# A change to a kernel

A Trainium2 kernel in Tile. Each change is traced through the code before it is run; then its result is given, and at the end why.

## The inputs

From the reference program:

~~~python
kernel_name = 'mk_decoder_preln_d1_seqx_r4_0c82c5'
~~~

The reference program's inputs, by name, type and shape:

~~~text
x: float32 [16, 128, 256]
ctx_1024: float32 [16, 128, 256]
mask_1x1xSxS2_bk0: bool [1, 1, 128, 128]
L0_attn_W_Q: float32 [16, 64, 256]
L0_attn_b_Q: float32 [16, 64]
L0_attn_W_K: float32 [16, 64, 256]
L0_attn_b_K: float32 [16, 64]
L0_attn_W_V: float32 [16, 64, 256]
L0_attn_b_V: float32 [16, 64]
L0_attn_W_O: float32 [16, 256, 64]
L0_attn_b_O: float32 [256]
L0_xattn_Wq: float32 [256, 256]
L0_xattn_bq: float32 [256]
L0_xattn_Wk: float32 [256, 256]
L0_xattn_bk: float32 [256]
L0_xattn_Wv: float32 [256, 256]
L0_xattn_bv: float32 [256]
L0_xattn_Wo: float32 [256, 256]
L0_xattn_bo: float32 [256]
L0_ffn_gate_w: float32 [8, 256]
L0_ffn_gate_b: float32 [8]
L0_ffn_rms_w: float32 [8]
L0_ffn_w1: float32 [8, 256, 512]
L0_ffn_b1: float32 [8, 512]
L0_ffn_w2: float32 [8, 512, 256]
L0_ffn_b2: float32 [8, 256]
~~~

## The kernel

This version passes the check below. Parts that the changes do not touch are left out, as marked.

~~~python
import heapq
import itertools
import math
from contextlib import ExitStack
import concourse.bass as bass
import concourse.tile as tile
from concourse import mybir
from concourse.masks import make_identity
from concourse._compat import with_exitstack
F32 = mybir.dt.float32
U8 = mybir.dt.uint8
I32 = mybir.dt.int32
AF = mybir.ActivationFunctionType
ALU = mybir.AluOpType
AX = mybir.AxisListType
P = 128
B, T, D = 16, 128, 256
NT = B * T
KD = D // P
H1, DH1 = 16, 64
HD1 = H1 * DH1
C1 = HD1 // P
H2, DH2 = 16, 16
C2 = 2
VW = 272
E, F = 8, 512
NF = E * F // P
GB = 2
NG = B // GB
GT = GB * T
NP = NF // 2
MT = 512
HT = MT // 2
LN_EPS = 1e-5
RMS_EPS = 2.0 ** -23
GATE_EPS = 1e-6
MASKED = -1e9
BQ1, BK1, BV1 = 0, 8, 16
BQ2, BK2, BV2 = 24, 28, 32
B1, B2 = 34, 66
NCOL = 82
BO1, BO2, GTB, RMS = 0, 256, 512, 520
NROW = 528
SLOT = 28.2
DUE = dict(
    S0=0.0, S1=1.0, max0=1.2, LNx=2.0, cvr=2.22, max1=2.34, LNxc=2.42, ex0a=2.72, T2b1=3.09,
    T2b2=3.53, T2b1e=3.72, q0=3.96, cvre=4.09, T2b2e=4.32, ex0b=4.44, r0a=4.92, mul0a=5.2,
    T2a1=5.7, ex1a=5.81, q0e=5.9, T2a2=6.14, r0b=6.5, k0=6.57, T2a1e=6.63, mul0b=6.78, ex1b=7.19,
    T2a2e=7.23, r1a=7.83, mul1a=8.11, CQ=8.31, ke0=8.56, r1b=8.76, mul1b=9.13, v0=9.18, q2T=9.38,
    xn1=10.44, T1a1=10.9, ab1=11.04, ve0=11.1, T1a2=11.34, T1a1e=11.54, T1b1=11.77, T1a2e=12.14,
    T1b2=12.21, LN1=12.64, T1b1e=12.74, LN1c=13.06, CS=13.08, T1b2e=13.34, msk0=14.23, SVa=14.25,
    SVb=15.15, atT0=15.42, msk1=16.02, CV=16.15, q1=17.2, atT1=17.21, at2T=17.81, cmax0=18.15,
    LN3=18.94, SO=19.16, q1e=19.29, LN3c=19.36, cex0a=19.66, cmax1=19.89, cex0b=21.03,
    cr0a=21.36, cmul0a=22.23, cex1a=22.4, cr0b=22.6, CO=22.61, xsSO=22.81, bn=23.22,
    cmul0b=23.25, v1=23.47, xsCO=23.72, cex1b=23.78, cr1a=24.06, bn3=24.19, cmul1a=24.34,
    root=24.79, k1=25.19, ve1=25.39, ke1=27.13, cr1b=27.14, ck=27.19, xn=27.27,
    cmul1b=27.42, xn3=27.77, cke=28.26, ab2=28.44, early0=6.65, early1=6.7, early=7.9,
    cross=13.9, st0=14.3, st1=14.8, st2=15.6, st3=16.2, st4=17.4, st5=17.9, st6=18.4, st7=18.9,
    st8=20.0, st9=20.5, st10=21.0, st11=21.5, late=31.7,
)
FIRST_DUE = dict(
    fk0=-11.4, fq0=-9.5, fk0e=-9.4, fq0e=-7.7, fk1=-7.2, norm1=-7.0, S0=-5.4, fk1e=-5.3, fq1=-4.4,
    max0=-4.0, ex0a=-2.7, fLN=-2.65, fq1e=-2.6, fv0=-2.3, fLNc=-1.4, r0a=-1.32, ex0b=-1.3,
    mul0a=-1.2, S1=-0.6, fv0e=0.1, r0b=0.15, mul0b=0.2, max1=0.4, fv1=0.41, ex1a=1.65, fv1e=3.0,
    r1a=3.1, mul1a=3.2, ex1b=3.6, cvre=5.0, r1b=5.1, mul1b=5.2, fab0=5.5, fab1=6.5,
)
PRE_STEPS = ("q0", "k0", "v0", "q1", "v1", "k1")
LATE_STATS = tuple(f"st{n}" for n in range(B - 4))
# ... lines 69 to 89 left out
):
# ... lines 91 to 102 left out
    const = ctx.enter_context(tc.tile_pool(name="const", bufs=1))
    small = ctx.enter_context(tc.tile_pool(name="small", bufs=6))
# ... lines 105 to 107 left out
    wx_p = both.enter_context(tc.tile_pool(name="w_cross", bufs=1))
    work = both.enter_context(tc.tile_pool(name="work", bufs=2))
    ps_mm = both.enter_context(
        tc.tile_pool(name="ps_mm", bufs=4, space=bass.MemoryType.PSUM, side="right")
    )
    ps_sc = scores.enter_context(tc.tile_pool(name="ps_sc", bufs=2, space=bass.MemoryType.PSUM))
    keep = ctx.enter_context(tc.tile_pool(name="keep", bufs=1, side="right"))
    we1 = ctx.enter_context(tc.tile_pool(name="w_experts1", bufs=1, side="right"))
    wp = alone.enter_context(tc.tile_pool(name="w_self", bufs=1, side="right"))
    ap = alone.enter_context(tc.tile_pool(name="a_self", bufs=2, side="right"))
    def psum_sc(name):
        return ps_sc.tile([P, 2, 512], F32, tag="sc", name=name)
    def psum_mm(name):
        return ps_mm.tile([P, 512], F32, tag="mm", name=name)
    ident = const.tile([P, P], F32, tag="ident", name="ident")
    make_identity(nc, ident)
    zeros = work.tile([P, T], F32, tag="xnT2", name="zeros")
    nc.vector.memset(zeros, 0.0)
    mm = psum_mm("mm_0")
    for n in range(11):
        nc.tensor.matmul(mm[:, :T], zeros, zeros, start=True, stop=True)
    xs = const.tile([P, B, D], F32, tag="xs", name="xs")
    wq = keep.tile([P, KD, HD1], F32, tag="k0", name="wq")
    wk = keep.tile([P, KD, HD1], F32, tag="k1", name="wk")
    wv = keep.tile([P, KD, HD1], F32, tag="k2", name="wv")
    wo = wp.tile([P, C1, D], F32, tag="wo", name="wo")
    colv = const.tile([P, NCOL], F32, tag="colv", name="colv")
    rowv = const.tile([P, NROW], F32, tag="rowv", name="rowv")
    msk = const.tile([P, T], U8, tag="msk", name="msk")
    def load_tokens(b0, n=2):
        nc.sync.dma_start(
            out=xs[:, b0 : b0 + n, :], in_=x[b0 : b0 + n].rearrange("b t d -> t b d")
        )
# ... lines 141 to 152 left out
    bqk2 = const.tile([P, 2, C2], F32, tag="bqk2", name="bqk2")
    for n, c0 in enumerate((BQ2, BK2)):
# ... lines 155 to 163 left out
    def context(g):
        c = work.tile([P, KD, GT], F32, tag="ctx", name=f"ctx{g}")
        nc.sync.dma_start(out=c, in_=ctxT[g])
        return c
    contexts = {0: context(0)}
    wx = wx_p.tile([P, 2, KD, D], F32, tag="wx", name="wx")
    wx_vo = wx_p.tile([P, 2, KD, D], F32, tag="wx_vo", name="wx_vo")
# ... lines 171 to 179 left out
    wgt = const.tile([P, KD, 32], F32, tag="wgt", name="wgt")
    nc.gpsimd.memset(wgt, 0.0)
    nc.sync.dma_start(out=wgt[:, :, :E], in_=wg)
    for b0 in range(4, B, 4):
# ... lines 184 to 186 left out
    QN = 4
    w1q, w2q = [None] * QN, [None] * QN
    def load_w1(i, pool):
        w = pool.tile([P, KD, E * F // QN], F32, tag=f"w1_{i}", name=f"w1_{i}")
        nc.sync.dma_start(out=w, in_=w1[:, :, i * E * F // QN : (i + 1) * E * F // QN])
        w1q[i] = w.rearrange("p k (q i c) -> p i k q c", i=2, c=P)
    def load_w2(i, pool):
        w = pool.tile([P, NF // QN, D], F32, tag=f"w2_{i}", name=f"w2_{i}")
        nc.sync.dma_start(out=w, in_=w2[:, NF // QN * i : NF // QN * (i + 1), :])
        w2q[i] = w.rearrange("p (q j) (i c) -> p i j q c", j=2, c=P)
    for i in range(2):
        load_w1(i, we1)
    bk1 = const.tile([P, C1], F32, tag="bk1", name="bk1")
    xnT = const.tile([P, KD, NT], F32, tag="xnT", name="xnT")
    lg = const.tile([P, B, E], F32, tag="lg", name="lg")
    gn = const.tile([P, B], F32, tag="gn", name="gn")
    b2 = const.tile([P, KD], F32, tag="b2", name="b2")
    def col(c, n=1):
        return colv[:, c : c + n]
    def urgent():
        return tc.high_priority()
    events = []
    now = [None]
    def at(name, f, *a):
        if now[0] is None:
            f(*a)
        else:
            heapq.heappush(events, (when(name), next(count), now[0], f, a))
    def due(name, f, *a):
        if now[0] is None:
            with urgent():
                f(*a)
        else:
            at(name, f, *a)
    def when(name):
        s = now[0]
        return s * SLOT + (FIRST_DUE[name] if s == 0 and name in FIRST_DUE else DUE[name])
    count = itertools.count()
    def run_slots(n):
        for s in range(n):
            now[0] = s
            slot(s)
        while events:
            _, _, now[0], f, a = heapq.heappop(events)
            f(*a)
        now[0] = None
    def inverse_root(v, n):
        y = small.tile([P, n], F32, tag=f"root{n}", name="root", bufs=6)
        t = small.tile([P, n], F32, tag=f"root_t{n}", name="root_t", bufs=2)
# ... lines 236 to 250 left out
    def variances(n):
        return small.tile([P, n, 2], F32, tag=f"mv{n}", name="mv")
    def statistics(mv, b):
        st = small.tile([P, 6], F32, tag="st", name="st")
        nc.vector.bn_stats(st, xs[:, b, :])
        nc.vector.bn_aggr(mv, st)
    def inverse_deviations(mv, bs):
        n = len(bs)
        v = small.tile([P, n], F32, tag=f"var{n}", name="var")
        nc.vector.tensor_scalar_add(v, mv[:, :, 1], LN_EPS)
        r = inverse_root(v, n)
        return {b: (mv[:, i, 0:1], r[:, i : i + 1]) for i, b in enumerate(bs)}
    def deviations(bs):
        mv = variances(len(bs))
        for i, b in enumerate(bs):
            statistics(mv[:, i, :], b)
        return inverse_deviations(mv, bs)
    def normalize(b, mean, r):
        xn = work.tile([P, D], F32, tag="xn", name="xn", bufs=6)
        nc.vector.tensor_scalar(xn, xs[:, b, :], mean, r, ALU.subtract, ALU.mult)
        return xn
    def transpose_tokens(xns, dst, name, copy=nc.scalar.copy):
        n = len(xns)
        tr = psum_mm("tr_x")[:, : KD * n * T].rearrange("p (k i t) -> p k i t", k=KD, i=n)
        for i, xn in enumerate(xns):
            for k in range(KD):
                nc.tensor.transpose(tr[:, k, i, :], xn[:, k * P : (k + 1) * P], ident)
        due(name, copy, dst, tr)
    def add_bias(b, r0):
        nc.gpsimd.tensor_add(xs[:, b, :], xs[:, b, :], rowv[:, r0 : r0 + D])
    def softmax(sc, x, h):
        w = {}
        def largest():
            w["pr"] = work.tile([P, 8, T], F32, tag=f"{x}pr", name=f"{x}pr")
            w["nmax"] = small.tile([P, 8], F32, tag="nmax", name="nmax")
            nc.vector.tensor_reduce(w["nmax"], sc, AX.X, ALU.max, negate=True)
        def exponentials(n):
            sums = w["sums", n] = small.tile([P, 4], F32, tag="sums", name="sums", bufs=8)
            for j in range(4):
                i = 4 * n + j
                nc.scalar.activation(
                    w["pr"][:, i, :],
                    sc[:, i, :],
                    AF.Exp,
                    bias=w["nmax"][:, i : i + 1],
                    scale=1.0,
                    accum_out=sums[:, j : j + 1],
                )
        def inverted(n):
            w["rinv", n] = small.tile([P, 4], F32, tag="rinv", name="rinv", bufs=8)
            nc.vector.reciprocal(w["rinv", n], w["sums", n])
        def normalized(n):
            four = w["pr"][:, 4 * n : 4 * n + 4]
            nc.gpsimd.tensor_tensor(
                four, four, w["rinv", n].unsqueeze(2).broadcast_to([P, 4, T]), ALU.mult
            )
# ... lines 307 to 312 left out
    def transposed(w, prT, n, name):
        tr = psum_mm("tr_p").rearrange("p (j t) -> p j t", j=4)
        for j in range(4):
            nc.tensor.transpose(tr[:, j, :], w["pr"][:, 4 * n + j, :], ident)
        due(name, nc.vector.tensor_copy, prT[:, 4 * n : 4 * n + 4, :], tr)
    entry = {}
    def self_norm(b):
        entry["xn1", b] = normalize(b, *first[b])
    def self_norm_transposed(b, name="LN1c"):
        xnT1 = ap.tile([P, KD, 1, T], F32, tag="xnT1", name="xnT1")
        transpose_tokens([entry.pop(("xn1", b))], xnT1, name)
        entry["xnT1", b] = xnT1
    def project(b, w, n, tag):
        mm = psum_mm("mm_qk").rearrange("p (c t) -> p c t", c=4)
        if n == 0:
            entry[tag, b] = ap.tile([P, C1, T], F32, tag=tag, name=tag)
        xnT1 = entry["xnT1", b]
        for i in range(4):
            c = 4 * n + i
            for k in range(KD):
                nc.tensor.matmul(
                    mm[:, i, :],
                    w[:, k, c * P : (c + 1) * P],
                    xnT1[:, k, 0, :],
                    start=(k == 0),
                    stop=(k == KD - 1),
                )
        return entry[tag, b], mm
    def queries(b, n, name="q{}e"):
        qT, mm = project(b, wq, n, "qT")
        due(
            name.format(n),
            nc.vector.tensor_tensor,
            qT[:, 4 * n : 4 * n + 4, :],
            mm,
            col(BQ1 + 4 * n, 4).unsqueeze(2).broadcast_to([P, 4, T]),
            ALU.add,
        )
    def keys(b, n, name="ke{}"):
        kT, mm = project(b, wk, n, "kT")
        def out():
            for i in range(4):
                c = 4 * n + i
                nc.scalar.activation(
                    kT[:, c, :], mm[:, i, :], AF.Identity,
                    bias=bk1[:, c : c + 1], scale=DH1 ** -0.5,
                )
        due(name.format(n), out)
    def values(b, n, name="ve{}"):
        mm = psum_mm("mm_v")
        if n == 0:
            entry["v", b] = ap.tile([P, HD1], F32, tag="v", name="v")
        f = slice(n * 512, (n + 1) * 512)
        for k in range(KD):
            nc.tensor.matmul(
                mm,
                entry["xnT1", b][:, k, 0, :],
                wv[:, k, f],
                start=(k == 0),
                stop=(k == KD - 1),
            )
        due(name.format(n), nc.scalar.copy, entry["v", b][:, f], mm)
    def self_scores(b, half):
        qT, kT = entry["qT", b], entry["kT", b]
        sc = psum_sc("sc1")
        for c in range(4):
            for j in range(2):
                r = slice(j * DH1, (j + 1) * DH1)
                nc.tensor.matmul(
                    sc[:, j, c * T : (c + 1) * T],
                    qT[r, 4 * half + c, :],
                    kT[r, 4 * half + c, :],
                    start=True,
                    stop=True,
                )
        entry["pr", b, half] = softmax(sc.rearrange("p j (c t) -> p (j c) t", c=4), "", half)
    def self_transposed(b, half, n):
        if n == 0:
            entry["prT", b, half] = work.tile([P, 8, T], F32, tag="prT", name="prT")
        transposed(entry["pr", b, half], entry["prT", b, half], n, f"T1{'ab'[half]}{n + 1}e")
    def self_values(b, half):
        if half == 0:
            entry["atT", b] = work.tile([P, C1, T], F32, tag="atT", name="atT")
        v, atT, prT = entry["v", b], entry["atT", b], entry["prT", b, half]
# ... lines 397 to 415 left out
    def self_output(b):
        atT = entry.pop(("atT", b))
        mm = psum_mm("mm_o")
        for c in range(C1):
            nc.tensor.matmul(
                mm[:, :D], atT[:, c, :], wo[:, c, :], start=(c == 0), stop=(c == C1 - 1)
            )
        due("xsSO", nc.vector.tensor_tensor, xs[:, b, :], mm[:, :D], xs[:, b, :], ALU.add)
    def cross_norm(b):
        xnT2 = work.tile([P, KD, 1, T], F32, tag="xnT2", name="xnT2")
        transpose_tokens([entry.pop(("xn", b))], xnT2, "LNxc")
        entry["xnT2", b] = xnT2
    def cross_keys(b):
        kT = work.tile([P, C2, 2, T], F32, tag="k2T", name="k2T")
        g, i = b // GB, b % GB
        mm = psum_mm("mm_k2")[:, : C2 * T].rearrange("p (m t) -> p m t", m=C2)
# ... lines 432 to 440 left out
        def out():
            for m in range(C2):
                for e in range(2):
                    nc.scalar.activation(
                        kT[:, m, e, :],
                        mm[:, m, :],
                        AF.Identity,
                        bias=bkp[:, e, m : m + 1],
                        scale=par[:, e : e + 1],
                    )
# ... lines 451 to 456 left out
        mm = psum_mm("mm_v2")
# ... lines 458 to 473 left out
    def cross_queries(b):
        xnT2 = entry.pop(("xnT2", b))
        qT = work.tile([P, C2, T], F32, tag="q2T", name="q2T")
        mm = psum_mm("mm_q2")[:, : C2 * T].rearrange("p (m t) -> p m t", m=C2)
# ... lines 478 to 493 left out
        qT, kT = entry.pop(("q2T", b)), entry.pop(("k2T", b))
# ... lines 495 to 509 left out
    def cross_softmax(b):
        for h, sc in enumerate(entry.pop(("sc2", b))):
            sc = sc.rearrange("p r (c t) -> p (r c) t", c=4)
            at(
                f"msk{h}",
                nc.vector.copy_predicated,
                sc,
                hidden_keys.unsqueeze(1).broadcast_to([P, 8, T]),
                masked.unsqueeze(2).broadcast_to([P, 8, T]),
            )
            entry["cpr", b, h] = softmax(sc, "c", h)
    def cross_transposed(b, half, n):
        if n == 0:
            entry["cprT", b, half] = work.tile([P, 8, T], F32, tag="cprT", name="cprT")
        transposed(entry["cpr", b, half], entry["cprT", b, half], n, f"T2{'ab'[half]}{n + 1}e")
    def cross_values(b):
        v = v2s[b // GB % 2]
        prT = [entry.pop(("cprT", b, n)) for n in range(2)]
# ... lines 528 to 540 left out
        atT = work.tile([P, C2, T], F32, tag="at2T", name="at2T")
# ... lines 542 to 547 left out
    def cross_output(b):
        atT = entry.pop(("at2T", b))
        mm = psum_mm("mm_o2")
        for k in range(KD):
            nc.tensor.matmul(
                mm[:, :D], atT[:, k, :], wx_vo[:, 1, k, :], start=(k == 0), stop=(k == KD - 1)
            )
        due("xsCO", nc.vector.tensor_tensor, xs[:, b, :], mm[:, :D], xs[:, b, :], ALU.add)
    def normalize_outputs(b1, b2):
        bs = [b for b in (b1, b2) if b is not None]
        w = {}
        def stats(i):
            if not w:
                w["mv"] = variances(len(bs))
            statistics(w["mv"][:, i, :], bs[i])
        def roots():
            w["found"] = inverse_deviations(w["mv"], bs)
        def normal(key, b):
            entry[key, b] = normalize(b, *w["found"][b])
# ... lines 567 to 574 left out
        if b2 is not None:
            at("xn3", normal, "xn3", b2)
    def expert_norm(b, copy=nc.scalar.copy):
        transpose_tokens(
            [entry.pop(("xn3", b))],
            xnT[:, :, b * T : (b + 1) * T].rearrange("p k (i t) -> p k i t", i=1),
            "LN3c",
            copy,
        )
    def gate_logits():
        mm = ps_h.tile([P, MT], F32, tag="hb", name="mm_g")
# ... lines 586 to 595 left out
        lgT = yp.tile([P, MT], F32, tag="yT", name="lgT")
        nc.scalar.copy(lgT, mm)
        return lgT
    def gate_transposed(lgT):
        tr = ps_h.tile([P, 4, P], F32, tag="hb", name="tr_g")
        for i in range(4):
            nc.tensor.transpose(tr[:, i, :], lgT[:, i * T : (i + 1) * T], ident)
        nc.vector.tensor_tensor(
            lg.rearrange("p (r i) e -> p i r e", i=4),
            tr.rearrange("p i (r w) -> p i r w", w=32)[:, :, :, :E],
            rowv[:, GTB : GTB + E].unsqueeze(1).unsqueeze(1).broadcast_to([P, 4, 4, E]),
            ALU.add,
        )
    def gates():
        def each(t):
            return t.unsqueeze(2).broadcast_to([P, B, E])
        sq = small.tile([P, B, E], F32, tag="sq", name="sq", bufs=1)
        nc.vector.tensor_mul(sq, lg, lg)
        ms = small.tile([P, B], F32, tag="ms", name="ms", bufs=1)
# ... lines 615 to 621 left out
        gmax = small.tile([P, B], F32, tag="gmax", name="gmax", bufs=1)
# ... lines 623 to 629 left out
        gsum = small.tile([P, B], F32, tag="gsum", name="gsum", bufs=1)
        nc.vector.tensor_reduce(gsum, lg, AX.X, ALU.add)
        nc.vector.reciprocal(gn, gsum)
        ge = small.tile([P, B], F32, tag="ge", name="ge", bufs=1)
# ... lines 634 to 636 left out
    PRE = 8
    pre = {}
    def pre_hidden(n, copy, name=None):
        p, i = n // 2, n % 2
        if n % 4 == 0:
            two = keep.tile([P, 2, 2, MT], F32, tag=f"k{(n // 4 + 3) % 4}", name="pre")
            pre[p], pre[p + 1] = two[:, 0], two[:, 1]
        mm = psum_mm("mm_h")
# ... lines 645 to 653 left out
    def slot(s):
        for half in range(2):
# ... lines 656 to 670 left out
        if s >= 2:
            at("CV", cross_values, s - 2)
            at("CO", cross_output, s - 2)
        if s >= 3:
            at("LN3", expert_norm, s - 3)
        if s + 2 < B:
            at("xn1", self_norm, s + 2)
            at("ab1", add_bias, s + 2, BO1)
            at("LN1", self_norm_transposed, s + 2)
        if s + 1 < B:
            for n in range(2):
                at(f"q{n}", queries, s + 1, n)
                at(f"k{n}", keys, s + 1, n)
                at(f"v{n}", values, s + 1, n)
        else:
            for n, name in enumerate(PRE_STEPS):
                copy = nc.vector.tensor_copy if name[0] == "q" else nc.scalar.copy
                out = f"q{name[1]}e" if name[0] == "q" else f"{name[0]}e{name[1]}"
                at(name, pre_hidden, n, copy, out)
        if s == 0:
            for n in range(2):
                at(f"fk{n}", keys, 0, n, "fk{}e")
                at(f"fq{n}", queries, 0, n, "fq{}e")
                at(f"fv{n}", values, 0, n, "fv{}e")
                at(f"fab{n}", add_bias, n, BO1)
            def second():
                first.update(deviations([1]))
                self_norm(1)
            at("norm1", second)
            at("fLN", self_norm_transposed, 1, "fLNc")
            mv2 = variances(2)
            for i in range(2):
                at(f"early{i}", statistics, mv2[:, i, :], 2 + i)
            at("early", lambda: first.update(inverse_deviations(mv2, [2, 3])))
            at("cross", for_cross)
            mv = variances(B - 4)
            for i, name in enumerate(LATE_STATS):
                at(name, statistics, mv[:, i, :], 4 + i)
            def rest():
                first.update(inverse_deviations(mv, list(range(4, B))))
            at("late", rest)
    v2s = []
    for i in range(2):
        v2 = wx_p.tile([P, GB, 2 * VW], F32, tag=f"v2_{i}", name=f"v2_{i}")
        nc.gpsimd.memset(v2, 0.0)
        v2s.append(v2)
    first = deviations([0])
    self_norm(0)
    self_norm_transposed(0)
    nc.vector.tensor_scalar_mul(bk1, colv[:, BK1 : BK1 + C1], DH1 ** -0.5)
    hidden_keys = const.tile([P, T], U8, tag="hidden_keys", name="hidden_keys")
    masked = const.tile([P, 1], F32, tag="masked", name="masked")
    par = const.tile([P, 2], F32, tag="par", name="par")
    bkp = const.tile([P, 2, C2], F32, tag="bkp", name="bkp")
# ... lines 725 to 740 left out
    we = ctx.enter_context(
        tc.tile_pool(name="w_experts", bufs=1, side="right", reuse_waits="tile")
# ... lines 743 to 747 left out
    ORDER = (2, 3, 4, 8, 1, 7, 5, 6)
    def sums():
        return [ps_y.tile([P, 2, HT], F32, tag=f"y{n}", name=f"y{n}") for n in range(4)], set()
    def cleared(bank, begun):
        new = bank not in begun
        begun.add(bank)
        return new
    def hidden_late(p):
        for i in range(2):
            h = pre[p][:, i]
            nc.scalar.activation(h, h, AF.Gelu, bias=col(B1 + 2 * p + i))
    def summed_plain(k, p, sums):
        ys, begun = sums
        for j in range(2):
            nc.tensor.matmul(
                ys[k].rearrange("p n t -> p (n t)"),
                w2q[p // (NP // QN)][:, k, j, p % (NP // QN)],
                pre[p][:, j],
                start=cleared(k, begun),
                stop=False,
                skip_group_check=True,
            )
    with tc.manual_schedule(
        engines={mybir.EngineType.PE, mybir.EngineType.Activation}
    ):
# ... lines 773 to 801 left out
        ps_y = ctx.enter_context(
            tc.tile_pool(name="ps_y", bufs=1, space=bass.MemoryType.PSUM, reuse_waits="tile")
        )
        ys = sums()
        def late(p):
            hidden_late(p)
            for k in range(KD):
                summed_plain(k, p, ys)
# ... lines 810 to 824 left out
    we2 = ctx.enter_context(
        tc.tile_pool(name="w_experts2", bufs=1, side="right", reuse_waits="tile")
    )
    load_w2(QN - 1, we2)
    cp = ctx.enter_context(tc.tile_pool(name="w_sums", bufs=1, reuse_waits="tile"))
    hp = ctx.enter_context(tc.tile_pool(name="hidden", bufs=2, reuse_waits="tile"))
    rp = ctx.enter_context(tc.tile_pool(name="right", bufs=2, reuse_waits="tile"))
    yp = ctx.enter_context(tc.tile_pool(name="y", bufs=1, reuse_waits="tile"))
    ps_h = ctx.enter_context(
        tc.tile_pool(name="ps_h", bufs=1, space=bass.MemoryType.PSUM, reuse_waits="tile")
    )
    def combined(w, pool, name):
        a = [[w[:, i, j] for j in range(2)] for i in range(2)]
        more = pool.tile([P, 3, NP // QN, P], F32, tag=name, name=name)
        s1, s2, s4 = (more[:, n] for n in range(3))
        nc.vector.tensor_add(s1, a[1][0], a[1][1])
        nc.vector.tensor_sub(s2, s1, a[0][0])
        nc.vector.tensor_sub(s4, a[0][1], s2)
        nc.vector.tensor_sub(a[1][0], a[0][0], a[1][0])
        return [a[0][0], a[0][1], s4, a[1][1], s1, s2, a[1][0]]
    def right(t, b11, b12, b21, b22):
        t1, t2, t3, t4 = (t[:, n] for n in range(4))
        nc.vector.tensor_sub(t1, b12, b11)
        nc.vector.tensor_sub(t3, b22, b12)
        nc.vector.tensor_sub(t2, b22, t1)
        nc.vector.tensor_sub(t4, b21, t2)
        return [b11, b21, b22, t4, t1, t2, t3]
    def token_factors(m):
        t = rp.tile([P, 4, HT], F32, tag="xt", name="xt")
        x4 = [[xnT[:, k, m * MT + n * HT : m * MT + (n + 1) * HT] for n in range(2)] for k in range(2)]
        return right(t, x4[0][0], x4[0][1], x4[1][0], x4[1][1])
    def product(out, left, rights, n, p, **flags):
        q = NP // QN
        nc.tensor.matmul(out, left[p // q][n - 1][:, p % q], rights[n - 1], **flags)
    def hidden_first(p, xr):
        a, b, e, f = (
            ps_h.tile([P, MT], F32, tag=f"h{n}", name=f"h{n}")[:, :HT] for n in "abef"
# ... lines 862 to 867 left out
        u = hp.tile([P, 4, HT], F32, tag="u", name="u")
# ... lines 869 to 873 left out
    def hidden_last(p, xr, first):
        a, e, f, u = first
        add = dict(start=False, stop=True, skip_group_check=True)
# ... lines 877 to 879 left out
        h = hp.tile([P, 2, 2, HT], F32, tag="h", name="h")
        c = hp.tile([P, 2, HT], F32, tag="c", name="c")
# ... lines 882 to 887 left out
        t = hp.tile([P, 4, HT], F32, tag="t", name="t")
        return right(t, h[:, 0, 0], h[:, 0, 1], h[:, 1, 0], h[:, 1, 1])
    def summed(ns, p, hr, sums):
        ys, begun = sums
        for n in ns:
            i = ORDER.index(n)
            product(
                ys[i // 2][:, i % 2], left2, hr, n, p,
                start=cleared(i // 2, begun), stop=(p == NP - 1), skip_group_check=True,
            )
    def emptied(sums, plain):
        y0, y1, y2, y3 = sums[0]
        yT = yp.tile([P, KD, MT], F32, tag="yT", name="yT")
        u = rp.tile([P, 4, HT], F32, tag="xt", name="yu")
# ... lines 902 to 913 left out
        def plus(y, other):
            nc.vector.tensor_add(y, y, other)
# ... lines 916 to 929 left out
    def summed_last(p, hr, sums):
        ys = {n: sums[0][i // 2][:, i % 2] for i, n in enumerate(ORDER)}
        yT = yp.tile([P, KD, MT], F32, tag="yT", name="yT")
        u = hp.tile([P, 4, HT], F32, tag="u", name="yu")
        def plus(out, k, y, other):
            nc.vector.scalar_tensor_tensor(out, y, b2[:, k : k + 1], other, ALU.add, ALU.add)
        def completed(*ns):
            summed(ns, p, hr, sums)
# ... lines 938 to 952 left out
    def finished(m, yT):
        def rest(i, bank):
            tr = ps_h.tile([P, 4, P], F32, tag=bank, name="tr_y")
            for j in range(2):
                for k in range(KD):
                    t0 = (2 * i + j) * P
                    nc.tensor.transpose(tr[:, 2 * j + k, :], yT[:, k, t0 : t0 + P], ident)
            ot = rp.tile([P, 2, D], F32, tag="ot", name="ot")
            b0 = m * (MT // P) + 2 * i
            for j in range(2):
                nc.vector.scalar_tensor_tensor(
                    ot[:, j, :],
                    tr[:, 2 * j : 2 * j + 2, :].rearrange("p k t -> p (k t)"),
                    gn[:, b0 + j : b0 + j + 1],
                    xs[:, b0 + j, :],
                    ALU.mult,
                    ALU.add,
                )
            nc.sync.dma_start(out=out[b0 : b0 + 2].rearrange("b t d -> t b d"), in_=ot)
        return rest
    left1, left2 = [None] * QN, [None] * QN
    def combine(i):
        pools = ((keep, f"k{2 * i}"), (keep, f"k{2 * i + 1}")) if i < 2 else (
            (cp, f"w1c_{i}"), (cp, f"w2c_{i}")
        )
        left1[i] = combined(w1q[i], *pools[0])
        left2[i] = combined(w2q[i], *pools[1])
    def experts():
        nonlocal ys
        rest = out = None
        xr = token_factors(0)
        combine(2)
        combine(3)
        for p in range(5, PRE - 1):
            for k in range(KD):
                summed_plain(k, p, ys)
        before = None
        for m in range(NT // MT):
            for p in range(0 if m else PRE, NP):
                if m and p == 0:
                    xr = token_factors(m)
                first = hidden_first(p, xr)
                if before is None:
                    summed_plain(0, PRE - 1, ys)
                else:
                    if before[0] == 0:
                        ys = sums()
                    summed((1, 2, 3), *before, ys)
                now = p, hidden_last(p, xr, first)
                if m == 0 and p == PRE + 2:
                    lgT = gate_logits()
                if m == 0 and p == PRE + 3:
                    gate_transposed(lgT)
                if p == 1 and out is not None:
                    rest = finished(m - 1, summed_up_later(*out))
                if p in (2, 3) and rest is not None:
                    rest(p - 2, "hb")
                if before is None:
                    summed_plain(1, PRE - 1, ys)
                else:
                    summed((7, 5, 6, 4), *before, ys)
                    if before[0] == NP - 1:
                        out = emptied(ys, m == 1)
                if m == 0 and p in (PRE, PRE + 1):
                    combine(p - PRE)
                if m == 0 and p == PRE + 3:
                    gates()
                before = now
        rest = finished(m, summed_last(*before, ys))
        for i, bank in enumerate(("hb", "hf")):
            rest(i, bank)
# ... lines 1024 to 1027 left out
    def by_rows(w):
        return w.reshape(-1, P, w.shape[1]).transpose(1, 0, 2)
    def padded_heads(w):
        w = w.reshape(H2, DH2, *w.shape[1:])
        wide = np.zeros((H2, 32, *w.shape[2:]), w.dtype)
        wide[:, :DH2] = w
        return wide.reshape(H2 * 32, *w.shape[2:])
    def columns(v):
        return v.reshape(-1, P).T
# ... lines 1037 to 1061 left out
def kernel(**inputs):
# ... lines 1063 to 1066 left out
    for name, a in _laid_out(inputs).items():
        arrays[f"in_{name}"] = a
        args.append(
            nc.dram_tensor(f"in_{name}", a.shape, mybir.dt.from_np(a.dtype), kind="ExternalInput").ap()
        )
    args.append(nc.dram_tensor("out_x", (B, T, D), F32, kind="ExternalOutput").ap())
# ... lines 1073 to 1077 left out
~~~

## The check

Each version is built for the chip and then run in the instruction-level simulator with its race detector on. The run must end, and the outputs must be finite and agree with the reference within bounds. A version can fail by a data race, a semaphore race, a deadlock, NaN or inf, wrong values, a read of memory that it has not written, or a refusal by the build. The simulator fills memory that was never written with NaN and refuses most reads of bytes that still belong to an earlier tile. Tile gives a tile its slot at its first write; tiles of one tag take their slots in the order in which the code first writes them, while other ready work may be reordered; a deadlock over slots is found when the kernel is built.

## Change 1, to the kernel above

~~~diff
--- before.py
+++ after.py
@@ -41,30 +41,45 @@
 NCOL = 82
 BO1, BO2, GTB, RMS = 0, 256, 512, 520
 NROW = 528
-SLOT = 28.2
+SLOT = 27.34
+EXTRA = 7.5
 DUE = dict(
-    S0=0.0, S1=1.0, max0=1.2, LNx=2.0, cvr=2.22, max1=2.34, LNxc=2.42, ex0a=2.72, T2b1=3.09,
-    T2b2=3.53, T2b1e=3.72, q0=3.96, cvre=4.09, T2b2e=4.32, ex0b=4.44, r0a=4.92, mul0a=5.2,
-    T2a1=5.7, ex1a=5.81, q0e=5.9, T2a2=6.14, r0b=6.5, k0=6.57, T2a1e=6.63, mul0b=6.78, ex1b=7.19,
-    T2a2e=7.23, r1a=7.83, mul1a=8.11, CQ=8.31, ke0=8.56, r1b=8.76, mul1b=9.13, v0=9.18, q2T=9.38,
-    xn1=10.44, T1a1=10.9, ab1=11.04, ve0=11.1, T1a2=11.34, T1a1e=11.54, T1b1=11.77, T1a2e=12.14,
-    T1b2=12.21, LN1=12.64, T1b1e=12.74, LN1c=13.06, CS=13.08, T1b2e=13.34, msk0=14.23, SVa=14.25,
-    SVb=15.15, atT0=15.42, msk1=16.02, CV=16.15, q1=17.2, atT1=17.21, at2T=17.81, cmax0=18.15,
-    LN3=18.94, SO=19.16, q1e=19.29, LN3c=19.36, cex0a=19.66, cmax1=19.89, cex0b=21.03,
-    cr0a=21.36, cmul0a=22.23, cex1a=22.4, cr0b=22.6, CO=22.61, xsSO=22.81, bn=23.22,
-    cmul0b=23.25, v1=23.47, xsCO=23.72, cex1b=23.78, cr1a=24.06, bn3=24.19, cmul1a=24.34,
-    root=24.79, k1=25.19, ve1=25.39, ke1=27.13, cr1b=27.14, ck=27.19, xn=27.27,
-    cmul1b=27.42, xn3=27.77, cke=28.26, ab2=28.44, early0=6.65, early1=6.7, early=7.9,
-    cross=13.9, st0=14.3, st1=14.8, st2=15.6, st3=16.2, st4=17.4, st5=17.9, st6=18.4, st7=18.9,
-    st8=20.0, st9=20.5, st10=21.0, st11=21.5, late=31.7,
+    S0=0.0, S1=1.0, max0=1.2, LNx=2.0, LN3=2.22, max1=2.34, LNxc=2.42, cvr=2.44, LN3c=2.72,
+    ex0a=3.02, T2b1=3.31, T2b2=3.75, T2b1e=3.94, CQ=4.18, cvre=4.39, T2b2e=4.54, ex0b=4.74,
+    T2a1=5.05, r0a=5.14, q2T=5.27, mul0a=5.42, T2a2=5.49, T2a1e=5.69, q1x=5.92, ex1a=6.11,
+    T2a2e=6.28, xn1=6.5, q1y=6.82, r0b=6.88, mul0b=7.16, qu0=7.49, r1a=7.69, v1=7.72, ex1b=7.99,
+    mul1a=8.19, qu1=8.21, qu2=8.64, qu3=9.07, LN1=9.44, r1b=9.56, ve1=9.64, q2x=9.66,
+    mul1b=9.84, LN1c=10.1, q2y=10.11, qc00=10.4, tf=10.62, ab1=11.0, qc1=11.21, CS=11.23,
+    qc0=11.56, msk0=12.38, T1a1=12.4, T1a2=12.84, T1a1e=13.03, T1b1=13.27, T1a2e=13.53,
+    msk1=13.57, T1b2=13.71, T1b1e=14.03, CV=14.24, T1b2e=14.53, cmax0=14.76, SVa=15.29,
+    at2T=15.9, cex0a=16.08, SVb=16.19, cmax1=16.24, CO=17.19, atT0=17.38, cex0b=17.45,
+    atT1=17.98, k1x=18.05, cr0a=18.58, xsCO=18.71, cex1a=18.82, cmul0a=18.86, k1y=18.95,
+    cr0b=19.05, bn3=19.18, SO=19.85, cmul0b=19.88, ku0=20.2, cr1a=20.4, cex1b=20.7, cmul1a=20.9,
+    ku1=20.92, ku2=21.35, ku3=22.03, cr1b=22.38, cmul1b=22.9, k2x=23.3, xsSO=23.5, k2y=23.75,
+    bn=23.91, kc00=23.95, root=24.51, ck=24.65, v0=25.52, cke=25.72, kc1=26.86, kc0=27.21,
+    ve0=27.44, xn=27.65, xn3=27.98, ab2=28.15, st0=14.3, st1=14.8, st2=15.6, st3=16.2, st4=17.4,
+    st5=17.9, st6=18.4, st7=18.9, st8=20.0, st9=20.5, st10=21.0, st11=21.5, late=38.1,
 )
 FIRST_DUE = dict(
-    fk0=-11.4, fq0=-9.5, fk0e=-9.4, fq0e=-7.7, fk1=-7.2, norm1=-7.0, S0=-5.4, fk1e=-5.3, fq1=-4.4,
-    max0=-4.0, ex0a=-2.7, fLN=-2.65, fq1e=-2.6, fv0=-2.3, fLNc=-1.4, r0a=-1.32, ex0b=-1.3,
-    mul0a=-1.2, S1=-0.6, fv0e=0.1, r0b=0.15, mul0b=0.2, max1=0.4, fv1=0.41, ex1a=1.65, fv1e=3.0,
-    r1a=3.1, mul1a=3.2, ex1b=3.6, cvre=5.0, r1b=5.1, mul1b=5.2, fab0=5.5, fab1=6.5,
+    fk0=-11.4, fq0=-9.5, fk0e=-9.4, fq0e=-7.7, fk1=-7.2, norm1=-7.0, S0=-5.4, fk1e=-5.3,
+    fq1=-4.4, max0=-4.0, ex0a=-2.7, fLN=-2.65, fq1e=-2.6, fv0=-2.3, fLNc=-1.4, r0a=-1.32,
+    ex0b=-1.3, mul0a=-1.2, S1=-0.6, fv0e=0.1, r0b=0.15, mul0b=0.2, max1=0.4, fv1=0.41,
+    ex1a=1.65, cvr=2.22, fv1e=3.0, r1a=3.1, mul1a=3.2, ex1b=3.6, q0=3.96, cvre=5.0, r1b=5.1,
+    mul1b=5.2, fab0=5.5, fab1=6.5, k0=6.57, early0=6.65, early1=6.7, q0e=7.0, early=7.9,
+    ke0=8.56, v0=9.18, xn1=10.44, T1a1=10.9, ab1=11.04, ve0=11.1, T1a2=11.34, T1a1e=11.54,
+    T1b1=11.77, T1a2e=12.14, T1b2=12.21, LN1=12.64, T1b1e=12.74, LN1c=13.06, T1b2e=13.34,
+    w0=13.6, cross=13.7, tf=13.9, SVa=14.25, SVb=15.15, atT0=15.42, q1=17.2, atT1=17.21,
+    k1=18.0, SO=19.16, q1e=19.29, ke1=19.6, w1=20.0, xsSO=22.81, bn=23.22, v1=23.47, root=24.79,
+    ck=25.2, ve1=25.39, q1x=26.9, cke=27.0, xn=27.27, qu0=27.4, q1y=27.8, qu1=28.2, ab2=28.44,
+    k1x=28.7, qu2=28.8, qu3=29.2, ku0=29.3, ku1=29.85, q2x=30.5, q2y=30.95, qc00=31.0,
+    k1y=31.85, qc1=32.0, qc0=32.4, k2x=32.8, ku2=32.9, ku3=33.3, kc00=33.3, k2y=33.4, kc1=34.5,
+    kc0=34.9,
 )
-PRE_STEPS = ("q0", "k0", "v0", "q1", "v1", "k1")
+PRE_STEPS = (
+    (14, "q1x", "qu1"), (14, "k1x", "kc00"),
+    (15, "q1x", "qu1"), (15, "v1", "ve1"), (15, "k1x", "kc00"), (15, "v0", "ve0"),
+)
+ON_ACT = ('T1a', 'T1b')
 LATE_STATS = tuple(f"st{n}" for n in range(B - 4))
 @with_exitstack
 def decoder_layer(
@@ -194,9 +209,13 @@
         w = pool.tile([P, NF // QN, D], F32, tag=f"w2_{i}", name=f"w2_{i}")
         nc.sync.dma_start(out=w, in_=w2[:, NF // QN * i : NF // QN * (i + 1), :])
         w2q[i] = w.rearrange("p (q j) (i c) -> p i j q c", j=2, c=P)
-    for i in range(2):
-        load_w1(i, we1)
+    load_w1(0, we1)
+    places = (
+        keep.tile([P, 4 * 512], F32, tag="k3", name="sums_q"),
+        we1.tile([P, 4 * 512], F32, tag="w1_1", name="sums_k"),
+    )
     bk1 = const.tile([P, C1], F32, tag="bk1", name="bk1")
+    bqk01 = const.tile([P, 2, C1 // 2], F32, tag="bqk01", name="bqk01")
     xnT = const.tile([P, KD, NT], F32, tag="xnT", name="xnT")
     lg = const.tile([P, B, E], F32, tag="lg", name="lg")
     gn = const.tile([P, B], F32, tag="gn", name="gn")
@@ -220,7 +239,9 @@
             at(name, f, *a)
     def when(name):
         s = now[0]
-        return s * SLOT + (FIRST_DUE[name] if s == 0 and name in FIRST_DUE else DUE[name])
+        if s == 0:
+            return FIRST_DUE[name] if name in FIRST_DUE else DUE[name]
+        return EXTRA + s * SLOT + DUE[name]
     count = itertools.count()
     def run_slots(n):
         for s in range(n):
@@ -266,7 +287,7 @@
             statistics(mv[:, i, :], b)
         return inverse_deviations(mv, bs)
     def normalize(b, mean, r):
-        xn = work.tile([P, D], F32, tag="xn", name="xn", bufs=6)
+        xn = work.tile([P, D], F32, tag="xn", name="xn", bufs=4)
         nc.vector.tensor_scalar(xn, xs[:, b, :], mean, r, ALU.subtract, ALU.mult)
         return xn
     def transpose_tokens(xns, dst, name, copy=nc.scalar.copy):
@@ -314,36 +335,60 @@
         tr = psum_mm("tr_p").rearrange("p (j t) -> p j t", j=4)
         for j in range(4):
             nc.tensor.transpose(tr[:, j, :], w["pr"][:, 4 * n + j, :], ident)
-        due(name, nc.vector.tensor_copy, prT[:, 4 * n : 4 * n + 4, :], tr)
+        copy = nc.scalar.copy if name[:3] in ON_ACT else nc.vector.tensor_copy
+        due(name, copy, prT[:, 4 * n : 4 * n + 4, :], tr)
+    def combined(a, more):
+        a = [[a[:, i, j] for j in range(2)] for i in range(2)]
+        s1, s2, s4 = (more[:, n] for n in range(3))
+        nc.vector.tensor_add(s1, a[1][0], a[1][1])
+        nc.vector.tensor_sub(s2, s1, a[0][0])
+        nc.vector.tensor_sub(s4, a[0][1], s2)
+        nc.vector.tensor_sub(a[1][0], a[0][0], a[1][0])
+        return [a[0][0], a[0][1], s4, a[1][1], s1, s2, a[1][0]]
+    def right(t, b11, b12, b21, b22):
+        t1, t2, t3, t4 = (t[:, n] for n in range(4))
+        nc.vector.tensor_sub(t1, b12, b11)
+        nc.vector.tensor_sub(t3, b22, b12)
+        nc.vector.tensor_sub(t2, b22, t1)
+        nc.vector.tensor_sub(t4, b21, t2)
+        return [b11, b21, b22, t4, t1, t2, t3]
     entry = {}
     def self_norm(b):
         entry["xn1", b] = normalize(b, *first[b])
-    def self_norm_transposed(b, name="LN1c"):
-        xnT1 = ap.tile([P, KD, 1, T], F32, tag="xnT1", name="xnT1")
-        transpose_tokens([entry.pop(("xn1", b))], xnT1, name)
-        entry["xnT1", b] = xnT1
+    def self_norm_transposed(bs, name="LN1c"):
+        g = bs[0] // 2
+        if bs[0] % 2 == 0:
+            entry["xnT1", g] = ap.tile([P, KD, 2, T], F32, tag="xnT1", name="xnT1")
+        i = bs[0] % 2
+        transpose_tokens(
+            [entry.pop(("xn1", b)) for b in bs], entry["xnT1", g][:, :, i : i + len(bs), :], name
+        )
+    def tokens(b, k):
+        return entry["xnT1", b // 2][:, k, b % 2, :]
+    def half_tile(b, tag, n):
+        entry[tag, b, n] = ap.tile(
+            [P, 4, T], F32, tag=f"{tag}{n}", name=f"{tag}{n}", bufs=3 - n
+        )
+        return entry[tag, b, n]
     def project(b, w, n, tag):
         mm = psum_mm("mm_qk").rearrange("p (c t) -> p c t", c=4)
-        if n == 0:
-            entry[tag, b] = ap.tile([P, C1, T], F32, tag=tag, name=tag)
-        xnT1 = entry["xnT1", b]
         for i in range(4):
             c = 4 * n + i
             for k in range(KD):
                 nc.tensor.matmul(
                     mm[:, i, :],
                     w[:, k, c * P : (c + 1) * P],
-                    xnT1[:, k, 0, :],
+                    tokens(b, k),
                     start=(k == 0),
                     stop=(k == KD - 1),
                 )
-        return entry[tag, b], mm
+        return half_tile(b, tag, n), mm
     def queries(b, n, name="q{}e"):
         qT, mm = project(b, wq, n, "qT")
         due(
             name.format(n),
             nc.vector.tensor_tensor,
-            qT[:, 4 * n : 4 * n + 4, :],
+            qT,
             mm,
             col(BQ1 + 4 * n, 4).unsqueeze(2).broadcast_to([P, 4, T]),
             ALU.add,
@@ -354,34 +399,99 @@
             for i in range(4):
                 c = 4 * n + i
                 nc.scalar.activation(
-                    kT[:, c, :], mm[:, i, :], AF.Identity,
+                    kT[:, i, :], mm[:, i, :], AF.Identity,
                     bias=bk1[:, c : c + 1], scale=DH1 ** -0.5,
                 )
         due(name.format(n), out)
+    paired = {}
+    def weight_sums(n):
+        f = slice(n * 512, (n + 1) * 512)
+        nc.vector.tensor_scalar_mul(wk[:, :, f], wk[:, :, f], DH1 ** -0.5)
+        for x, w in (("q", wq), ("k", wk)):
+            a = w[:, :, f].rearrange("p k (q i c) -> p i k q c", i=2, c=P)
+            more = places["qk".index(x)][:, n * 768 : (n + 1) * 768]
+            paired[x, n] = combined(a, more.rearrange("p (n q c) -> p n q c", n=3, c=P))
+    def pair_factors(b0):
+        t = places[b0 // 2 % 2][:, 1536:].rearrange("p (n t) -> p n t", n=4)
+        x4 = [[tokens(b0 + i, k) for i in range(2)] for k in range(2)]
+        paired[b0] = right(t, x4[0][0], x4[0][1], x4[1][0], x4[1][1])
+    def paired_steps(x, b0, n):
+        v = {}
+        bias = col(BQ1, C1) if x == "q" else bk1
+        bias = [bias[:, 4 * n + i : 4 * n + 4 : 2] for i in range(2)]
+        b01 = bqk01[:, "qk".index(x), 2 * n : 2 * n + 2]
+        def product(m, out, clears=False):
+            for q in range(2):
+                nc.tensor.matmul(
+                    out[:, q, :], paired[x, n][m - 1][:, q], paired[b0][m - 1],
+                    start=clears and q == 0, stop=True, skip_group_check=True,
+                )
+        def bank():
+            t = psum_mm("mm_qk").rearrange("p (o q t) -> p o q t", o=2, t=T)
+            return t[:, 0], t[:, 1]
+        def with_bias(out, y, i):
+            for q in range(2):
+                nc.scalar.activation(
+                    out[:, q], y[:, q], AF.Identity, bias=bias[i][:, q : q + 1], scale=1.0
+                )
+        def first():
+            v["a"], v["b"] = bank()
+            product(1, v["a"], clears=True)
+            product(6, v["b"])
+            u = v["u"] = ap.tile([P, 2, 2, T], F32, tag="su", name="su")
+            due(f"{x}u0", with_bias, u[:, 0], v["a"], 1)
+            due(f"{x}u1", nc.vector.tensor_tensor, u[:, 0], u[:, 0], v["b"], ALU.add)
+        def second():
+            v["f"], v["e"] = bank()
+            product(7, v["f"], clears=True)
+            product(5, v["e"])
+            v["out"] = [
+                half_tile(b0 + i, f"{x}T", n).rearrange("p (q i) t -> p i q t", i=2)
+                for i in range(2)
+            ]
+            u, out = v["u"], v["out"]
+            due(f"{x}u2", nc.vector.tensor_tensor, u[:, 1], u[:, 0], v["f"], ALU.add)
+            due(f"{x}u3", nc.vector.tensor_tensor, out[1][:, 1], u[:, 1], v["e"], ALU.add)
+        def third():
+            product(2, v["a"])
+            due(f"{x}c00", with_bias, v["out"][0][:, 0], v["a"], 0)
+        def fourth():
+            product(4, v["f"])
+            product(3, v["e"])
+            u, out = v["u"], v["out"]
+            due(f"{x}c1", nc.vector.tensor_tensor, out[0][:, 1], u[:, 0], v["f"], ALU.add)
+            def rest():
+                for q in range(2):
+                    nc.vector.scalar_tensor_tensor(
+                        out[1][:, 0, q], v["e"][:, q], b01[:, q : q + 1], u[:, 0, q],
+                        ALU.add, ALU.add,
+                    )
+            due(f"{x}c0", rest)
+        return {f"{x}1x": first, f"{x}1y": second, f"{x}2x": third, f"{x}2y": fourth}
     def values(b, n, name="ve{}"):
         mm = psum_mm("mm_v")
-        if n == 0:
+        if ("v", b) not in entry:
             entry["v", b] = ap.tile([P, HD1], F32, tag="v", name="v")
         f = slice(n * 512, (n + 1) * 512)
         for k in range(KD):
             nc.tensor.matmul(
                 mm,
-                entry["xnT1", b][:, k, 0, :],
+                tokens(b, k),
                 wv[:, k, f],
                 start=(k == 0),
                 stop=(k == KD - 1),
             )
         due(name.format(n), nc.scalar.copy, entry["v", b][:, f], mm)
     def self_scores(b, half):
-        qT, kT = entry["qT", b], entry["kT", b]
+        qT, kT = entry["qT", b, half], entry["kT", b, half]
         sc = psum_sc("sc1")
         for c in range(4):
             for j in range(2):
                 r = slice(j * DH1, (j + 1) * DH1)
                 nc.tensor.matmul(
                     sc[:, j, c * T : (c + 1) * T],
-                    qT[r, 4 * half + c, :],
-                    kT[r, 4 * half + c, :],
+                    qT[r, c, :],
+                    kT[r, c, :],
                     start=True,
                     stop=True,
                 )
@@ -673,19 +783,26 @@
             at("CO", cross_output, s - 2)
         if s >= 3:
             at("LN3", expert_norm, s - 3)
-        if s + 2 < B:
-            at("xn1", self_norm, s + 2)
-            at("ab1", add_bias, s + 2, BO1)
-            at("LN1", self_norm_transposed, s + 2)
+        bs = [2, 3] if s == 0 else [s + 3, s + 4] if s % 2 and s + 4 < B else []
+        for b in bs:
+            at("xn1", self_norm, b)
+            at("ab1", add_bias, b, BO1)
+        if bs:
+            at("LN1", self_norm_transposed, bs)
+            at("tf", pair_factors, bs[0])
+        b0 = s + 2 - s % 2
+        if b0 < B:
+            for x in "qk":
+                for name, f in paired_steps(x, b0, s % 2).items():
+                    at(name, f)
         if s + 1 < B:
             for n in range(2):
-                at(f"q{n}", queries, s + 1, n)
-                at(f"k{n}", keys, s + 1, n)
                 at(f"v{n}", values, s + 1, n)
-        else:
-            for n, name in enumerate(PRE_STEPS):
-                copy = nc.vector.tensor_copy if name[0] == "q" else nc.scalar.copy
-                out = f"q{name[1]}e" if name[0] == "q" else f"{name[0]}e{name[1]}"
+        if s == B - 2:
+            at("S0", load_w1, 1, we1)
+        for n, (s1, name, out) in enumerate(PRE_STEPS):
+            if s1 == s:
+                copy = nc.vector.tensor_copy if out == "qu1" else nc.scalar.copy
                 at(name, pre_hidden, n, copy, out)
         if s == 0:
             for n in range(2):
@@ -693,11 +810,14 @@
                 at(f"fq{n}", queries, 0, n, "fq{}e")
                 at(f"fv{n}", values, 0, n, "fv{}e")
                 at(f"fab{n}", add_bias, n, BO1)
+                at(f"q{n}", queries, 1, n)
+                at(f"k{n}", keys, 1, n)
+                at(f"w{n}", weight_sums, n)
             def second():
                 first.update(deviations([1]))
                 self_norm(1)
             at("norm1", second)
-            at("fLN", self_norm_transposed, 1, "fLNc")
+            at("fLN", self_norm_transposed, [1], "fLNc")
             mv2 = variances(2)
             for i in range(2):
                 at(f"early{i}", statistics, mv2[:, i, :], 2 + i)
@@ -716,8 +836,10 @@
         v2s.append(v2)
     first = deviations([0])
     self_norm(0)
-    self_norm_transposed(0)
+    self_norm_transposed([0])
     nc.vector.tensor_scalar_mul(bk1, colv[:, BK1 : BK1 + C1], DH1 ** -0.5)
+    for n, b in enumerate((col(BQ1, C1), bk1)):
+        nc.vector.tensor_sub(bqk01[:, n, :], b[:, 0::2], b[:, 1::2])
     hidden_keys = const.tile([P, T], U8, tag="hidden_keys", name="hidden_keys")
     masked = const.tile([P, 1], F32, tag="masked", name="masked")
     par = const.tile([P, 2], F32, tag="par", name="par")
@@ -833,22 +955,6 @@
     ps_h = ctx.enter_context(
         tc.tile_pool(name="ps_h", bufs=1, space=bass.MemoryType.PSUM, reuse_waits="tile")
     )
-    def combined(w, pool, name):
-        a = [[w[:, i, j] for j in range(2)] for i in range(2)]
-        more = pool.tile([P, 3, NP // QN, P], F32, tag=name, name=name)
-        s1, s2, s4 = (more[:, n] for n in range(3))
-        nc.vector.tensor_add(s1, a[1][0], a[1][1])
-        nc.vector.tensor_sub(s2, s1, a[0][0])
-        nc.vector.tensor_sub(s4, a[0][1], s2)
-        nc.vector.tensor_sub(a[1][0], a[0][0], a[1][0])
-        return [a[0][0], a[0][1], s4, a[1][1], s1, s2, a[1][0]]
-    def right(t, b11, b12, b21, b22):
-        t1, t2, t3, t4 = (t[:, n] for n in range(4))
-        nc.vector.tensor_sub(t1, b12, b11)
-        nc.vector.tensor_sub(t3, b22, b12)
-        nc.vector.tensor_sub(t2, b22, t1)
-        nc.vector.tensor_sub(t4, b21, t2)
-        return [b11, b21, b22, t4, t1, t2, t3]
     def token_factors(m):
         t = rp.tile([P, 4, HT], F32, tag="xt", name="xt")
         x4 = [[xnT[:, k, m * MT + n * HT : m * MT + (n + 1) * HT] for n in range(2)] for k in range(2)]
@@ -975,8 +1081,9 @@
         pools = ((keep, f"k{2 * i}"), (keep, f"k{2 * i + 1}")) if i < 2 else (
             (cp, f"w1c_{i}"), (cp, f"w2c_{i}")
         )
-        left1[i] = combined(w1q[i], *pools[0])
-        left2[i] = combined(w2q[i], *pools[1])
+        for left, w, (pool, tag) in ((left1, w1q, pools[0]), (left2, w2q, pools[1])):
+            more = pool.tile([P, 3, NP // QN, P], F32, tag=tag, name=tag)
+            left[i] = combined(w[i], more)
     def experts():
         nonlocal ys
         rest = out = None
~~~

### Trace

1. The hunks, in order.
 - Timing tables: `SLOT` 27.34, new `EXTRA`, `DUE`/`FIRST_DUE` rewritten, `PRE_STEPS` as triples, `ON_ACT`.
 - Loads: only `w1_0` is loaded early. `places` takes tags `k3` and `w1_1`, 8192 B each. New const `bqk01`.
 - `when`: slot 0 reads `FIRST_DUE` first, later slots add `EXTRA`.
 - `xn` goes from 6 to 4 buffers.
 - `transposed` copies T1 on ScalarE. `combined` and `right` move up.
 - `xnT1` holds two blocks. `qT`/`kT` become half tiles, 3 buffers for half 0 and 2 for half 1.
 - New `weight_sums`, `pair_factors`, `paired_steps`, with tag `su` and two `mm` banks per projection.
 - `values` guards on the entry. `slot` schedules pairs, moves `load_w1(1)` to slot 14 and spreads `PRE_STEPS`.
 - `combine` passes the tile in.

2. Algebra. Rows are output chunk parity, columns tokens `b0`, `b0+1`. With `s1=A21+A22`, `s2=s1-A11`, `s4=A12-s2`, `s3=A11-A21` and `t4=b21-t2`, the seven products are the Winograd ones with P4 negated.
 - `u0 = P1+bodd+P6`; `u1 = u0+P7`; `out[1][:,1] = u1+P5`, which is C22.
 - `third` gives P1+P2 plus the even bias, C11.
 - `fourth` turns f into P7+P4, so `u0+f` is C21; e becomes P5+P3, and `e + b01 + u0` is C12, since `b01` is even minus odd bias.
 All four agree. Chunks: `"p (q i) t -> p i q t"` gives 2q+i, as the weights' `(q i c)` does, and the bias slice for n=1, i=1 is columns 5 and 7.

3. Weights overwritten in place: can an unpaired projection read them afterwards? `combined` replaces A21, and `wk` is scaled. `fq0`, `fk0`, `q0`=3.96 and `k0`=6.57 precede `w0`=13.6; `q1`=17.2 and `k1`=18.0 precede `w1`=20.0. `w0` touches columns 0–511 only. Paired keys use `scale=1.0` on scaled weights and scaled `bk1`. Each half is scaled once.

4. PSUM bits. `product(1, a, clears=True)` has start on q=0 only. The Trainium skill's PSUM page says the first-matmul flag clears the whole bank's bits and that later matmuls without it overwrite where the bit is clear. So q=1 and `product(6, b)` overwrite. `product(2, a)` then adds onto P1. The second bank behaves the same with P7, P5, then P4, P3. No second clear occurs inside either bank.
 Is a read before it is extended? `qu0` 7.49 < `q2x` 9.66; `qu2` 8.64 and `qu3` 9.07 < `q2y` 10.11. Keys: 20.2 < 23.3; 21.35, 22.03 < 23.75. Slot 0: 27.4 < 30.5; 29.2 < 30.95; 29.3 < 32.8; 32.9, 33.3 < 33.4. The code order is right and Tile orders the accesses.

5. `mm` banks, four available. In a steady slot at 9.44, `q1x` (to 10.4), `q1y` (to 11.56), `v1` (to 9.64) and `LN1` (to 10.1) are live: exactly four. At 3.75: `cvr`, `T2b1`, `T2b2`. At 19.85: `k1x`, `k1y`, `SO`. At 25.52: `k1y`, `ck`, `v0`. Slot 0 at 28.7 has three, at 31.85 three. If every step takes one bank, no allocation needs a release coded later. `cross_value_rows` and `self_values` are partly unprinted; 9.44 involves neither.

6. Half tiles. Half 0: in slot 0, block 1 is live until S0 of slot 1, and `qu3` then `qc00` open blocks 3 and 2: three. In slot 2, block 3 is live and 5 and 4 open: three again. Half 1: blocks 0 and 1 come in slot 0; pair 2,3 opens in slot 1 after S1 at 1.0; pair 4,5 in slot 3 after S1 there: two suffice. The last needed write in time is `kc0` at 27.21 of slot 1, for S1 of slot 2 at 28.34 on the same scale. The pair 14,15 is made in slots 12 and 13.

7. `xnT1`, two buffers. g=1 opens in slot 0 at 12.64. g=2 opens in slot 1; g=0's last reader is `v1` in slot 0. g=3 opens in slot 3; g=1's last reader is `values(3)` in slot 2. Slot 11 makes blocks 14,15; slot 13 gives an empty list. `first` for blocks 4 on is set by `late`=38.1, before `xn1` of slot 1 at 7.5+27.34+6.5=41.34. Blocks 2,3: `early` 7.9 before 10.44. `ab1` follows `xn1` and the statistics.

8. `places`. Sums take 2×768=1536 columns, factors 512: 2048 in all, no overlap. Factors alternate by `b0 // 2 % 2`: b0=4 writes place 0 in slot 1 while b0=2 is read from place 1; b0=6 rewrites place 1 in slot 3. Last readers are in slot 13: queries to 10.11, keys to 23.75. `load_w1(1)` comes at slot 14's start, `pre_hidden(0)` takes `k3` at 5.92 of slot 14, and n=4 takes `k0` in slot 15 after the last `wq` read. n=0..5 use quarter 0 of `w1` by the printed p//(NP//QN) indexing; `pre_hidden`'s body is partly left out.

9. `xn` at four. Norms for cross and expert open at 27.65 and 27.98 and are consumed at 2.0 and 2.22 of the next slot (29.34, 29.56); two `xn1` live 6.5 to 9.44. At most two are live at once in the loop. The tail's use is unprinted.

10. Other moves. `v1` now precedes `v0`, and `("v", b) not in entry` lets either open the tile; v(s+1) first writes at 9.64, when v(s-1) is finished, so two buffers hold. `mul1b` 9.84 < `T1a1` 12.4; `T1b2e` 14.53 < `SVa`; `atT1` 17.98 < `SO` 19.85; `at2T` 15.9 < `CO`; `xsCO` 18.71 < `bn3`; `xsSO` 23.5 < `bn`. `cex1b` 20.7 frees the score banks before the next S0. Each printed name has a `DUE` or slot-0 entry.

11. Operands. New VectorE additions take one PSUM input plus SBUF, within the PSUM page's one-PSUM-input limit; inputs start at partition 0. ScalarE writes SBUF from PSUM with `[P,1]` biases. GpSimd gets nothing new in PSUM.

12. Space. `ap` was 2048+8192+8192+8192=26624 B; now 4096 + 20480 + 8192 + 4096 = 36864. `xn` gives back 2048, so growth is about 8.2 KB. Printed tiles: const about 37032, keep 32768, `we1` 16384, `wo` 8192, cross 16896, work 59392, `ap` 36864, together 207528 B. The `small` pool adds roughly 4.6 KB, giving about 212100 against 212992 (208 KiB per the SBUF page). Unprinted tags prevent an exact total. It is tight but does not exceed on the printed lines.

13. Weighing. No printed access fails. The riskiest new access is the reopened accumulation of P2, P3, P4 in held banks; it closes with `start=clears and q == 0` and the due order of step 4. The residual risk is a build refusal for space, then bank slots in unprinted steps. The forecast is a pass.

Verdict before the run: it passes the check (chance of passing: 82 in 100).

### Result

The version passed the check. It also gave the right result on a Trainium2 chip.

## Why change 1 passed

A near version read memory that it had not written, or went out of bounds:

~~~text
RuntimeError: Attempt to read data for sbuf tensor mv_199 (id: 45) accessed memory that's uninitialized
~~~

From that version to this one (the hunks that bear on the fault; 5 others are left out):

~~~diff
--- before.py
+++ after.py
@@ -59,5 +59,5 @@
     bn=23.91, kc00=23.95, root=24.51, ck=24.65, v0=25.52, cke=25.72, kc1=26.86, kc0=27.21,
     ve0=27.44, xn=27.65, xn3=27.98, ab2=28.15, st0=14.3, st1=14.8, st2=15.6, st3=16.2, st4=17.4,
-    st5=17.9, st6=18.4, st7=18.9, st8=20.0, st9=20.5, st10=21.0, st11=21.5, late=3.3,
+    st5=17.9, st6=18.4, st7=18.9, st8=20.0, st9=20.5, st10=21.0, st11=21.5, late=38.1,
 )
 FIRST_DUE = dict(
~~~

The run does not isolate one weakest place. The near version shows one that is easy to break: the order of `late` against the late statistics. For slot 0, `when` returns `FIRST_DUE[name]` or else `DUE[name]`, and `late` stands only in `DUE`. Heap events run by that time, so `late=38.1` runs `rest` after `st0=14.3` to `st11=21.5`. Those events fill `mv = variances(B - 4)`, which `rest` reads through `mv[:, :, 1]`. It also precedes slot 1's `xn1`, at 7.5 + 27.34 + 6.5 = 41.34, the first use of those results.

With `late=3.3`, `rest` is issued before any of the twelve statistics. Tile orders accesses as traced and has no earlier write to wait for. The message says an uninitialized read of `mv_199`; likely this twelve-block tile, since `early=7.9` follows `early0=6.65` and `early1=6.7`. The deciding rule, from the code and the message: a read must be traced after the write that fills its bytes.

The other risk, the reopened accumulation, is held by `start=clears and q == 0`: the PSUM page of the Trainium skill says a first-matmul flag clears the bits of the whole bank on the quadrants written. One clear per bank lets products 2, 4 and 3 add.

The trace in hindsight. One sentence of step 6 is false: `kc0` at 27.21 of slot 1 writes `out[1][:, 0, q]`, which is block 3 for slot 3. The last key write that S1 of slot 2 needs is `kc1` at 26.86, into `out[0][:, 1]`; it still precedes 28.34, so the conclusion stands. Step 4 decided the accumulation and step 7 the order of `late` against its first use; both hold when recounted. Step 7 tested one side only: 38.1 before 41.34. It did not set `late` against `st11=21.5`, the bound that the near version breaks, so the real risk was closed in part, and step 13 ranked another access first. Step 5's bank counts rest partly on left-out steps, step 8 on an unprinted `pre_hidden` body, step 9 on the unprinted tail, and step 12 on an estimate for `small` and unprinted tags. The pass settles, for the build and the simulator, the doubts about space and bank slots. The chip run also gave the right result.

To carry over. When a change retimes events whose issue order comes from a time table, check each moved reader against the last event that writes its tile as well as against its first consumer, using the formula for that slot.
